# A change to a kernel

A Trainium2 kernel in raw Bass for eight cores. Each change is traced through the code before it is run; then its result is given, and at the end why.

## The inputs

From the reference program:

~~~python
kernel_name = 'mk_recurrent_d1_jaxref_1024_9f5075'
def setup_inputs(seed: int = 0):
    np.random.seed(seed)
    _w = jnp.asarray
    def _L0_attn_setup():
        import jax, jax.numpy as jnp
        import numpy as np
        DECAY_MIN = 0.9
        DECAY_MAX = 0.999
        def _reference_tuple_inner(x, Wq, Wk, Wv, Wo, bo, Wg, bg, decay_param):
            B, L, D = x.shape
            M = Wq.shape[1]
            decay = DECAY_MIN + jax.nn.sigmoid(decay_param) * (DECAY_MAX - DECAY_MIN)
            q = x @ Wq
            k = x @ Wk
            v = x @ Wv
            gates = jax.nn.sigmoid(x @ Wg + bg)[..., 0]
            S0 = jnp.zeros((B, M, M), x.dtype)
            def scan_fn(S, inp):
                q_t, k_t, v_t, g_t = inp
                gk = k_t * g_t[:, None]
                gv = v_t * g_t[:, None]
                S = decay * S + gk[:, :, None] * gv[:, None, :]
                out_t = jnp.einsum('bd,bde->be', q_t, S)
                return (S, out_t)
            S_final, outs = jax.lax.scan(scan_fn, S0, (q.transpose(1, 0, 2), k.transpose(1, 0, 2), v.transpose(1, 0, 2), gates.T))
            outs = outs.transpose(1, 0, 2)
            y = outs @ Wo + bo
            return (y, S_final)
        key = jax.random.key(seed)
        ks = jax.random.split(key, 6)
        B, L, D, M = (8, 4096, 1024, 64)
        s = 0.02
        return {'x': jax.random.normal(ks[0], (B, L, D), jnp.float32), 'Wq': jax.random.normal(ks[1], (D, M), jnp.float32) * s, 'Wk': jax.random.normal(ks[2], (D, M), jnp.float32) * s, 'Wv': jax.random.normal(ks[3], (D, M), jnp.float32) * s, 'Wo': jax.random.normal(ks[4], (M, D), jnp.float32) * s, 'bo': jnp.zeros((D,), jnp.float32), 'Wg': jax.random.normal(ks[5], (D, 1), jnp.float32) * s, 'bg': jnp.zeros((1,), jnp.float32), 'decay_param': jnp.full((1,), 0.5, jnp.float32)}
    _L0_attn_in = _L0_attn_setup()
    def _L0_ffn_setup():
        import jax, jax.numpy as jnp
        import numpy as np
        DIM = 1024
        HIDDEN = 3072
        SCALE = 1.0 / 127.0
        def _dequant(w_int, dtype):
            return w_int.astype(dtype) * jnp.asarray(SCALE, dtype)
        key = jax.random.key(seed)
        k_x, k_g, k_u, k_d = jax.random.split(key, 4)
        x = jax.random.normal(k_x, (4, 2048, DIM), dtype=jnp.float32)
        w_gate = jax.random.randint(k_g, (HIDDEN, DIM), -127, 128, dtype=jnp.int32)
        w_up = jax.random.randint(k_u, (HIDDEN, DIM), -127, 128, dtype=jnp.int32)
        w_down = jax.random.randint(k_d, (DIM, HIDDEN), -127, 128, dtype=jnp.int32)
        return {'x': x, 'w_gate': w_gate, 'w_up': w_up, 'w_down': w_down}
    _L0_ffn_in = _L0_ffn_setup()
    _d = {
        "L0_attn_x": _L0_attn_in["x"],
        "L0_attn_Wq": _L0_attn_in["Wq"],
        "L0_attn_Wk": _L0_attn_in["Wk"],
        "L0_attn_Wv": _L0_attn_in["Wv"],
        "L0_attn_Wo": _L0_attn_in["Wo"],
        "L0_attn_bo": _L0_attn_in["bo"],
        "L0_attn_Wg": _L0_attn_in["Wg"],
        "L0_attn_bg": _L0_attn_in["bg"],
        "L0_attn_decay_param": _L0_attn_in["decay_param"],
        "L0_ffn_w_gate": _L0_ffn_in["w_gate"],
        "L0_ffn_w_up": _L0_ffn_in["w_up"],
        "L0_ffn_w_down": _L0_ffn_in["w_down"],
    }
    _x0 = _d["L0_attn_x"]
    _d["L0_attn_x"] = jax.random.normal(jax.random.fold_in(jax.random.key(seed), 1), (4, 4096, 1024), dtype=_x0.dtype)
    del _x0
    return _d
~~~

## The kernel

This version passes the check below. Parts that the changes do not touch are left out, as marked.

~~~python
import numpy as np
import ml_dtypes
from contextlib import ExitStack
import concourse.bass as bass
import concourse.mybir as mybir
from concourse.bass_utils import run_bass_kernel_spmd
F32 = mybir.dt.float32
F16 = mybir.dt.float16
BF16 = mybir.dt.bfloat16
I32 = mybir.dt.int32
AF = mybir.ActivationFunctionType
OP = mybir.AluOpType
D = 1024
M = 64
H = 3072
N = 2048
NH = N // 2
NCH = N // 128
HCH = NCH // 2
NDC = D // 128
NHC = H // 128
WC = 194
NXS = 4
NGU = 5
NPAIR = NHC // 2
NCST = 64 + 192 + 4 + NCH + 2
QS = float(np.float32(1.0 / 127.0))
HS = 2.0 ** -7
EPS = 1e-5
DECAY_MIN, DECAY_MAX = 0.9, 0.999
SIDE = ("tr", "cw", "kvg", "qkT", "px", "S0", "score", "recur")
PLAIN = [(0, 0), (1, 0), (0, 1), (1, 1)]
DSEQ = [(0, 1), (0, 5), (0, 2), (0, 6), (1, 1), (0, 7), (0, 3), (0, 4), (1, 5), (1, 6), (1, 2), (1, 7), (1, 3), (1, 4)]
# ... lines 34 to 36 left out
    for k, (P, m) in enumerate(DSEQ[28 * half:28 * half + 28]):
        p = P % 4
        sums = lambda *which: [("SD", (P + 1, i)) for i in which] if p < 3 else []
# ... lines 40 to 79 left out
def stage_order():
# ... lines 81 to 133 left out
    hooks = {0: [("recur", 4)], 1: [("score", 5), ("mask", 5)], 4: [("recur", 5), ("score", 6), ("mask", 6)],
             6: [("recur", 6), ("score", 7), ("mask", 7)], 8: [("recur", 7)]}
    hook = lambda k: hooks.setdefault(k, [])
    at = (7, 8, 9, 11, 12, 13, 15, 16)
    normed = [k + 2 for k in at]
# ... lines 139 to 175 left out
def build_nc():
    nc = bass.Bass("TRN2", target_bir_lowering=False)
    xpfm = nc.dram_tensor("xpfm", [8, 128, NDC * 256], F32, kind="ExternalInput").ap()
    xtm = nc.dram_tensor("xtm", [N, D], F32, kind="ExternalInput").ap()
    wall = nc.dram_tensor("wall", [128, NDC * WC], F32, kind="ExternalInput").ap()
    wob = nc.dram_tensor("wob", [M + 1, D], F32, kind="ExternalInput").ap()
    wgu = nc.dram_tensor("wgu", [NHC, 128, 2048], I32, kind="ExternalInput").ap()
    wdt = nc.dram_tensor("wdt", [NHC, 128, 1024], I32, kind="ExternalInput").ap()
    cst = nc.dram_tensor("cst", [128, NCST], F32, kind="ExternalInput").ap()
    out = nc.dram_tensor("out", [N, D], F32, kind="ExternalOutput").ap()
    order = stage_order()
    with ExitStack() as stack:
        E_ = stack.enter_context
        sb = lambda name, shape, dt: E_(nc.sbuf_tensor(name, shape, dt))
# ... lines 190 to 234 left out
        xp = [t[:].bitcast(BF16) for t in xr]
        sg = [sg_all[:, 512 * i:512 * i + 512] for i in range(3)]
        id16 = con[:, 0:64].bitcast(F16)
        idb, tril, mean_w = (con[:, 64 * i:64 * i + 64].bitcast(BF16) for i in range(1, 4))
# ... lines 239 to 241 left out
        bank = [E_(nc.psum_tensor(f"bank{i}", [128, 512], F32)) for i in range(8)]
        W_A, W_B, W_D = bank[4:6], bank[0:2], bank[2:4]
        sem = lambda name: E_(nc.semaphore(name))
# ... lines 245 to 247 left out
        ld_x = [sem(f"ld_x{i}") for i in range(8)]
        ld_xp = [sem(f"ld_xp{i}") for i in range(2)]
        ld_gate = [sem(f"ld_gate{i}") for i in range(NGU)]
        ld_up = [sem(f"ld_up{i}") for i in range(NGU)]
        ld_wd = [sem(f"ld_wd{i}") for i in range(2)]
        ld_tc = [sem(f"ld_tc{i}") for i in range(3)]
        ld_res = [sem(f"ld_res{i}") for i in range(2)]
        st_out = [sem(f"st_out{i}") for i in range(2)]
        pe_cw = sem("pe_cw")
        pe_tr = sem("pe_tr")
        pe_kvg = sem("pe_kvg")
        pe_qkT = sem("pe_qkT")
        pe_px = sem("pe_px")
        pe_S0 = sem("pe_S0")
        pe_score = sem("pe_score")
        pe_recur = sem("pe_recur")
        pe_gate = sem("pe_gate")
        pe_up = sem("pe_up")
        pe_m1 = sem("pe_m1")
        pe_m2 = sem("pe_m2")
        pe_m3 = sem("pe_m3")
        pe_m4 = sem("pe_m4")
        pe_m5 = sem("pe_m5")
        pe_m6 = sem("pe_m6")
        pe_m7 = sem("pe_m7")
        pe_wo = sem("pe_wo")
        pe_dprod = sem("pe_dprod")
        act_norm = sem("act_norm")
        act_xnT = sem("act_xnT")
        act_qkT = sem("act_qkT")
        act_pxsq = sem("act_pxsq")
        act_silu = sem("act_silu")
        act_seed = sem("act_seed")
        act_final = sem("act_final")
        act_dseed = sem("act_dseed")
        dve_const = sem("dve_const")
        dve_dcy = sem("dve_dcy")
        dve_cw = sem("dve_cw")
        dve_bst = sem("dve_bst")
        dve_mv = sem("dve_mv")
        dve_ve = sem("dve_ve")
        dve_xnT = sem("dve_xnT")
        dve_kvg = sem("dve_kvg")
        dve_zn = sem("dve_zn")
        dve_gate = sem("dve_gate")
        dve_kvs = sem("dve_kvs")
        dve_su = sem("dve_su")
        dve_px = sem("dve_px")
        dve_pstep = sem("dve_pstep")
        dve_pve = sem("dve_pve")
        dve_pzn = sem("dve_pzn")
        dve_kvp = sem("dve_kvp")
        dve_S0 = sem("dve_S0")
        dve_mask = sem("dve_mask")
        dve_state = sem("dve_state")
# ... lines 303 to 320 left out
        def x_tile(i):
            if 4 <= i < 8:
                return wd[:, (i + 4) * 2048:(i + 5) * 2048].bitcast(F32)
            return xs[i % NXS][:]
        def x_landed(i):
            return (ld_x[i], 16) if i < 8 else (ld_x[i % NXS], 16 * (i // NXS))
        def xnT_by_act(i):
            return i in (1, 6) or i >= 8
        def xnT_done(i):
            if xnT_by_act(i):
                return act_xnT, sum(xnT_by_act(j) for j in range(i + 1))
            return dve_xnT, sum(not xnT_by_act(j) for j in range(i + 1))
        def read_out(stage, i):
            if stage == "tr":
                return xnT_done(i)
            sem_of = {"cw": dve_cw, "kvg": dve_kvg, "qkT": act_qkT, "px": dve_px, "S0": dve_S0,
                      "score": dve_mask, "recur": dve_state}
            return sem_of[stage], i + 1
        side_bank, side_free, at = {}, {}, [None, None]
        for n, unit in enumerate(u for u in order if u[0] in SIDE and not (u[0] == "tr" and u[1] < 8)):
            side_bank[unit] = bank[6 + n % 2]
            if at[n % 2]:
# ... lines 343 to 346 left out
        def gu_loads(idx):
            return 16 * (idx // NGU + 1)
        def hcols(hc, n0, n):
            return slice(hc * NH + n0, hc * NH + n0 + n)
        DGROUP = ((0, 0), (1, 1), (0, 1), (1, 0))
        def dprod(P, m):
            return DSEQ.index((P, m)) + 1
        spare = [SD_home[0][:, 1536:2048], SD_home[1][:, 1536:2048], S_w[1][:, 512:1024], S_w[3][:, 512:1024]]
        def TD_home(half, i, d, n):
            if i == 1:
                return wd_cols(d, 1, n)
            if half == 0:
                if i == 2:
                    return xnT[:, d * 512:(d + n) * 512]
                if i == 3 and d >= 8:
                    return spare[d - 8]
                return gu[(4 + d // 4) % NGU if i == 3 else 1 + d // 4][:, d % 4 * 512:(d % 4 + n) * 512]
# ... lines 364 to 369 left out
        def TD_copy(i, d):
            return bass.AP(hT, 2 * d * NH + (i - 2) * 256, [[NHC * NH, 128], [NH, 2], [1, 256]])
        def TD_copied(P, i):
            return (i == 2 and P in (2, 3)) or (i in (3, 4) and P == 3)
        def wd_cols(hc, dh, n):
            if n == 1:
                return wd[:, hc * 1024 + dh * 512:hc * 1024 + dh * 512 + 512]
            return bass.AP(wd, hc * 1024 + dh * 512, [[NHC * 1024, 128], [1024, n], [1, 512]])
        def td_done(half, i):
            return ((6, 9, 12, 15), (6, 21, 24, 27))[half][i - 1]
        def sd_done(P, i):
            return 18 * (P // 4) + 4 * (P % 4) + 2 + i
        def SD_chunks(i, d, n):
            if i < 3:
                return SD_home[i - 1][:, d * 128:(d + n) * 128]
            return S_w[(2 if i == 3 else 0) + d // 8][:, d % 8 * 128:(d % 8 + n) * 128]
        def res_added(f):
            return (pool_res, f + 1) if f < 16 else (dve_res, f - 15)
        D_A, D_B, D_D = bank[4:6], bank[0], bank[2]
        D_WO = [bank[1], bank[3], bank[1], bank[3]]
        block = stack.enter_context(nc.Block())
        @block.tensor
        def _(pe):
            def gate(k):
# ... lines 394 to 402 left out
                for dc in range(NDC):
                    mm = pe.matmul(out=bank[2 * (k % 3)][:], lhsT=gu[hc % NGU][:, dc * 128:(dc + 1) * 128],
                                   rhs=xnT[:, dc * NH + nh * 512:dc * NH + nh * 512 + 512],
                                   start=(dc == 0), stop=(dc == NDC - 1))
                mm.then_inc(pe_gate, 1)
            def up(k):
                hc, nh = PLAIN[k]
                if nh == 0:
                    pe.wait_ge(ld_up[hc % NGU], gu_loads(hc))
                for dc in range(NDC):
                    mm = pe.matmul(out=bank[2 * (k % 3) + 1][:],
                                   lhsT=gu[hc % NGU][:, 1024 + dc * 128:1024 + (dc + 1) * 128],
                                   rhs=xnT[:, dc * NH + nh * 512:dc * NH + nh * 512 + 512],
                                   start=(dc == 0), stop=(dc == NDC - 1))
                mm.then_inc(pe_up, 1)
            def product(out, weight, moving, start):
                for d in range(4):
                    mm = pe.matmul(out=out[:], lhsT=weight(d), rhs=moving(d), start=(start and d == 0),
                                   stop=(d == 3), skip_group_check=True)
                return mm
            def win(k):
                g, q = k // 4, k % 4
                w, half, first = g - 1, g // NPAIR, g in (1, NPAIR)
                buf = [gu[(2 * g + i) % NGU] for i in range(2)]
                A = lambda m, r, c: lambda d: buf[r - 1][:, m * 1024 + (4 * c - 4 + d) * 128:
                                                         m * 1024 + (4 * c - 3 + d) * 128]
                B = lambda r, c: lambda d: xnT[:, (4 * r - 4 + d) * NH + (c - 1) * 512:
                                               (4 * r - 4 + d) * NH + c * 512]
                S = lambda i, m: lambda d: S_w[i - 1][:, m * 512 + d * 128:m * 512 + (d + 1) * 128]
                T = lambda i: lambda d: T_w[i - 1][:, d * 512:(d + 1) * 512]
                if q == 0:
# ... lines 434 to 436 left out
                    else:
                        pe.wait_ge(act_silu, 4 * g)
                    product(W_A[0], A(0, 1, 1), B(1, 1), True).then_inc(pe_m1, 1)
                    product(W_D[0], S(1, 0), T(1), True).then_inc(pe_m5, 1)
                    if g == NPAIR:
                        pe.wait_ge(act_final, 16)
                        pe.wait_ge(dve_sg, 16)
                    else:
                        pe.wait_ge(dve_h, 4 * g)
                    product(W_A[1], A(1, 1, 1), B(1, 1), True).then_inc(pe_m1, 1)
                    product(W_D[1], S(1, 1), T(1), True).then_inc(pe_m5, 1)
                elif q == 1:
                    pe.wait_ge(dve_S, 4 * w + 2)
                    pe.wait_ge(act_seed, 4 * w + 1)
                    product(W_A[0], S(2, 0), T(2), False).then_inc(pe_m6, 1)
                    product(W_B[0], A(0, 1, 2), B(2, 1), False).then_inc(pe_m2, 1)
                    pe.wait_ge(act_seed, 4 * w + 3)
                    product(W_A[1], S(2, 1), T(2), False).then_inc(pe_m6, 1)
                    product(W_B[1], A(1, 1, 2), B(2, 1), False).then_inc(pe_m2, 1)
                elif q == 2:
                    if first:
                        pe.wait_ge(dve_S, 4 * w + 4)
                    pe.wait_ge(dve_add, 4 * w + 1)
                    product(W_A[0], S(3, 0), T(3), False).then_inc(pe_m7, 1)
                    product(W_D[0], S(4, 0), B(2, 2), False).then_inc(pe_m3, 1)
                    pe.wait_ge(dve_add, 4 * w + 2)
                    product(W_A[1], S(3, 1), T(3), False).then_inc(pe_m7, 1)
                else:
                    if first:
                        pe.wait_ge(dve_T, 4 * half + 4)
                    pe.wait_ge(dve_add, 4 * w + 3)
                    product(W_A[0], A(0, 2, 2), T(4), False).then_inc(pe_m4, 1)
                    product(W_D[1], S(4, 1), B(2, 2), False).then_inc(pe_m3, 1)
                    pe.wait_ge(dve_add, 4 * w + 4)
                    product(W_A[1], A(1, 2, 2), T(4), False).then_inc(pe_m4, 1)
            def dproduct(out, h, w, start, d0=0, d1=12):
                for d in range(d0, d1):
                    mm = pe.matmul(out=out[:], lhsT=h(d), rhs=w(d), start=(start and d == 0),
                                   stop=(d == 11), skip_group_check=True)
                return mm
            def wo_product(P, n):
                r, dh = DGROUP[n]
                f, c = 4 * P + n, 2 * P + r
                if f == 0:
                    pe.wait_ge(ld_wo, 16)
                if f >= 2:
                    pe.wait_ge(dve_sg, f - 1)
                pe.wait_ge(dve_state, c + 1)
                pe.matmul(out=D_WO[n][:], lhsT=outsa[:, c % 8 * 128:(c % 8 + 1) * 128],
                          rhs=wo[:, dh * 512:(dh + 1) * 512], start=True, stop=True).then_inc(pe_wo, 1)
            def dp(P, m):
                half, p = P // 4, P % 4
                hblk = lambda r, c: lambda d: hT[:, hcols(12 * (c - 1) + d, (2 * p + r - 1) * 128, 128)]
                wblk = lambda r: lambda d: wd_cols(12 * (r - 1) + d, r - 1, 1)
                B21 = lambda d: wd_cols(12 + d, 0, 1)
                sums = lambda i: lambda d: SD_chunks(i, d, 1)
                tsum = lambda i: lambda d: TD_copy(i, d) if TD_copied(P, i) else TD_home(half, i, d, 1)
                A = D_A[p % 2]
                if m == 1:
                    if p == 0:
                        pe.wait_ge(act_silu, 4 * NPAIR * (half + 1))
                    elif p >= 2:
                        pe.wait_ge(act_final, 4 * P - 4)
                    if P == 0:
                        pe.wait_ge(ld_wd[0], 16 * 12)
                        pe.wait_ge(ld_wd[1], 16 * 12)
                    mm = dproduct(A, hblk(1, 1), wblk(1), True)
                elif m == 5:
                    if p == 0:
                        pe.wait_ge(dve_h, 4 * NPAIR * (half + 1))
                        pe.wait_ge(dve_TD, td_done(half, 1))
                    else:
                        pe.wait_ge(act_final, 4 * P - 1)
                    pe.wait_ge(dve_SD, sd_done(P, 1))
                    mm = dproduct(D_D, sums(1), tsum(1), True)
                elif m == 6:
                    pe.wait_ge(act_dseed, 2 * P + 1)
                    if p == 0:
                        pe.wait_ge(dve_TD, td_done(half, 2))
                    elif P == 2:
                        pe.wait_ge(ld_tc[0], 16)
                    pe.wait_ge(dve_SD, sd_done(P, 2))
                    mm = dproduct(A, sums(2), tsum(2), False)
                elif m == 2:
                    pe.wait_ge(act_dseed, 2 * P + 1)
                    mm = dproduct(D_B, hblk(1, 2), B21, False)
                elif m == 7:
                    pe.wait_ge(dve_dadd, 2 * P + 1)
                    if p == 0:
                        pe.wait_ge(dve_TD, td_done(half, 3))
                    elif P == 3:
                        pe.wait_ge(ld_tc[1], 16 * 6)
                    pe.wait_ge(dve_SD, sd_done(P, 3))
                    mm = dproduct(A, sums(3), tsum(3), False)
                elif m == 3:
                    pe.wait_ge(dve_SD, sd_done(P, 4))
                    mm = dproduct(D_D, sums(4), wblk(2), False)
                else:
                    pe.wait_ge(dve_dadd, 2 * P + 2)
                    if p == 0:
                        pe.wait_ge(dve_TD, td_done(half, 4))
                    elif P == 3:
                        pe.wait_ge(ld_tc[2], 16 * 3)
                    dproduct(A, hblk(2, 2), tsum(4), False, 0, 6)
                    wo_product(P, 3)
                    mm = dproduct(A, hblk(2, 2), tsum(4), False, 6, 12)
                mm.then_inc(pe_dprod, 1)
            pe.wait_ge(ld_const, 16)
            for stage, i in order:
                ps = side_bank.get((stage, i))
                if (stage, i) in side_free:
                    pe.wait_ge(*side_free[stage, i])
                if stage == "warm":
                    for n in range(i):
                        pe.matmul(out=bank[7][:, 0:384], lhsT=idb, rhs=kbf, start=True, stop=True)
                elif stage == "tr":
                    if 4 <= i < 8:
                        pe.wait_ge(*xnT_done(i - 2))
                    pe.wait_ge(act_norm, i + 1)
                    for dc in range(NDC):
                        mm = pe.transpose(out=ps.bitcast(F16)[:, dc * 128:(dc + 1) * 128],
                                          in_=xnt[i % 2][:, dc * 128:(dc + 1) * 128],
                                          identity=id16)
                    mm.then_inc(pe_tr, 1)
                elif stage == "cw":
                    for dc in range(NDC):
                        mm = pe.matmul(out=ps[:, 0:129], lhsT=mean_w,
                                       rhs=wa[:, dc * WC:dc * WC + 129],
                                       start=(dc == 0), stop=(dc == NDC - 1))
                    mm.then_inc(pe_cw, 1)
                elif stage == "kvg":
                    if i == 0:
                        pe.wait_ge(ld_wa, 16)
                    pe.wait_ge(*xnT_done(i))
                    for dc in range(NDC):
                        c0 = dc * NH + (i % 8) * 128
                        mm = pe.matmul(out=ps[:, 0:WC], lhsT=xnT[:, c0:c0 + 128],
                                       rhs=wa[:, dc * WC:(dc + 1) * WC],
                                       start=(dc == 0), stop=(dc == NDC - 1))
                    mm.then_inc(pe_kvg, 1)
                elif stage == "qkT":
                    c = i % 8
# ... lines 579 to 583 left out
                elif stage == "px":
# ... lines 585 to 592 left out
                    for dc in range(NDC):
                        mm = pe.matmul(out=ps[:, 130:131], lhsT=xpsq[i % 2][:, dc * 128:(dc + 1) * 128],
                                       rhs=wa[:, 129:130],
                                       start=(dc == 0), stop=(dc == NDC - 1))
                    mm.then_inc(pe_px, 1)
                elif stage == "S0":
                    pe.wait_ge(dve_kvp, 2)
                    for cc in range(NCH):
                        mm = pe.matmul(out=ps[:, 0:M], lhsT=kvp[:, cc * 128:(cc + 1) * 128],
                                       rhs=kvp[:, cc * 128 + 64:(cc + 1) * 128],
                                       start=(cc == 0), stop=(cc == NCH - 1))
                    mm.then_inc(pe_S0, 1)
                elif stage == "score":
                    c = i % 8
# ... lines 607 to 609 left out
                    pe.matmul(out=ps[:, 0:128], lhsT=qkT[:, c * 256 + 128:(c + 1) * 256],
                              rhs=qkT[:, c * 256:c * 256 + 128],
                              start=True, stop=True).then_inc(pe_score, 1)
                elif stage == "recur":
                    c = i % 8
# ... lines 615 to 621 left out
                    pe.matmul(out=ps[:, 0:128], lhsT=kvs[:, c * 128 + 64:(c + 1) * 128 + 64], rhs=pt[i % 2][:],
                              start=True, stop=False)
                    pe.matmul(out=ps[:, 0:128], lhsT=S_bf[i % 2][:],
                              rhs=qkT[:, c * 256:c * 256 + 128], start=False, stop=True)
                    pe.matmul(out=ps[:, 128:192], lhsT=kvs[:, c * 128:(c + 1) * 128],
                              rhs=kvs[:, c * 128 + 64:(c + 1) * 128],
                              start=True, stop=True).then_inc(pe_recur, 1)
                elif stage == "gate":
                    gate(i)
# ... lines 631 to 636 left out
                elif stage == "wo":
                    wo_product(*i)
        @block.vector
        def _(v):
            def B_blk(r, c):
                return bass.AP(xnT, (4 * r - 4) * NH + (c - 1) * 512, [[NDC * NH, 128], [NH, 4], [1, 512]])
            def A_blk(g, r, c):
                return bass.AP(gu[(2 * g + r - 1) % NGU], (4 * c - 4) * 128,
                               [[2048, 128], [1024, 2], [1, 512]])
            def wait_weights(g, r):
                idx = 2 * g + r - 1
                v.wait_ge(ld_gate[idx % NGU], gu_loads(idx))
                v.wait_ge(ld_up[idx % NGU], gu_loads(idx))
            def S1(g):
                wait_weights(g, 1)
                wait_weights(g, 2)
                v.tensor_tensor(out=S_w[0][:], in0=A_blk(g, 2, 1), in1=A_blk(g, 2, 2),
                                op=OP.add).then_inc(dve_S, 1)
            def S2(g):
                v.wait_ge(dve_S, 4 * (g - 1) + 1)
                v.tensor_tensor(out=S_w[1][:], in0=S_w[0][:], in1=A_blk(g, 1, 1),
                                op=OP.subtract).then_inc(dve_S, 1)
            def S3(g):
                v.tensor_tensor(out=S_w[2][:], in0=A_blk(g, 1, 1), in1=A_blk(g, 2, 1),
                                op=OP.subtract).then_inc(dve_S, 1)
            def S4(g):
                v.wait_ge(dve_S, 4 * (g - 1) + 2)
                v.tensor_tensor(out=S_w[3][:], in0=A_blk(g, 1, 2), in1=S_w[1][:],
                                op=OP.subtract).then_inc(dve_S, 1)
            def h_of(g, r, c, up, silu):
                v.scalar_tensor_tensor(out=hT[:, hcols((2 * g + r - 1) % NHC, (c - 1) * 512, 512)],
                                       in0=up, scalar=QS * HS, in1=silu, op0=OP.mult,
                                       op1=OP.mult).then_inc(dve_h, 1)
            def h_blk(P, r, c, d, n):
                return bass.AP(hT, (12 * (c - 1) + d) * NH + (2 * (P % 4) + r - 1) * 128,
                               [[NHC * NH, 128], [NH, n], [1, 128]])
            def SD_1(P, d, n):
                v.tensor_tensor(out=SD_chunks(1, d, n), in0=h_blk(P, 2, 1, d, n), in1=h_blk(P, 2, 2, d, n),
                                op=OP.add).then_inc(dve_SD, 1)
            def SD_2(P, d, n):
                v.tensor_tensor(out=SD_chunks(2, d, n), in0=SD_chunks(1, d, n), in1=h_blk(P, 1, 1, d, n),
                                op=OP.subtract).then_inc(dve_SD, 1)
            def SD_3(P):
                for d, n in ((0, 8), (8, 4)):
                    op = v.tensor_tensor(out=SD_chunks(3, d, n), in0=h_blk(P, 1, 1, d, n), in1=h_blk(P, 2, 1, d, n),
                                         op=OP.subtract)
                op.then_inc(dve_SD, 1)
            def SD_4(P):
                v.wait_ge(dve_SD, sd_done(P, 2))
                for d, n in ((0, 8), (8, 4)):
                    op = v.tensor_tensor(out=SD_chunks(4, d, n), in0=h_blk(P, 1, 2, d, n), in1=SD_chunks(2, d, n),
                                         op=OP.subtract)
                op.then_inc(dve_SD, 1)
            def SD_sum(P, i):
                if i == 1:
                    v.wait_ge(pe_dprod, dprod(P - 1, 5))
                    SD_1(P, 0, 12)
                elif i == 2:
                    v.wait_ge(pe_dprod, dprod(P - 1, 6))
                    v.wait_ge(dve_SD, sd_done(P, 1))
                    SD_2(P, 0, 12)
                elif i == 3:
                    if P % 4:
                        v.wait_ge(pe_dprod, dprod(P - 1, 7))
                    else:
                        v.wait_ge(pe_m3, 2 * (NPAIR * (P // 4 + 1) - 1))
                    SD_3(P)
                else:
                    if P % 4:
                        v.wait_ge(pe_dprod, dprod(P - 1, 3))
                    SD_4(P)
            def TD_sum(half, i, n):
# ... lines 709 to 730 left out
                        op = v.tensor_tensor(out=TD_home(half, 3, d, c), in0=TD_home(half, 2, d, c),
                                             in1=wd_cols(d, 0, c), op=OP.subtract)
                    op.then_inc(dve_TD, 1)
                else:
                    v.wait_ge(pe_m4, 2 * (NPAIR * (half + 1) - 1))
                    d, c = 4 * n, 4
                    v.tensor_tensor(out=TD_home(half, 4, d, c), in0=wd_cols(12 + d, 0, c), in1=TD_home(half, 2, d, c),
                                    op=OP.subtract).then_inc(dve_TD, 1)
            def add_C12(P):
                v.wait_ge(act_dseed, 2 * P + 2)
                v.wait_ge(pe_dprod, dprod(P, 6))
                v.tensor_tensor(out=D_D[:], in0=D_A[P % 2][:], in1=m5[P % 2][:], op=OP.add).then_inc(dve_dadd, 1)
            def add_C22(P):
                v.wait_ge(pe_dprod, dprod(P, 7))
                v.tensor_tensor(out=m5[P % 2][:], in0=D_A[P % 2][:], in1=m5[P % 2][:],
                                op=OP.add).then_inc(dve_dadd, 1)
            def dfin(P, n):
                r, dh = DGROUP[n]
                f, chunk, cols = 4 * P + n, 2 * P + r, slice(dh * 512, (dh + 1) * 512)
                if f == 31:
                    v.wait_ge(pe_wo, 32)
                    v.wait_ge(ld_res[r], 16 * 8)
                    parts = [slice(0, 256), slice(256, 512)]
                    for k, part in enumerate(parts):
                        v.wait_ge(act_final, 32 + k)
                        v.tensor_tensor(out=sg[f % 3][:, part], in0=sg[f % 3][:, part], in1=D_WO[n][:, part],
                                        op=OP.mult).then_inc(dve_sg, 1)
                    for k, part in enumerate(parts):
                        v.wait_ge(dve_sg, 32 + k)
                        v.tensor_tensor(out=xr[r][:, dh * 512:(dh + 1) * 512][:, part], in0=sg[f % 3][:, part],
                                        in1=xr[r][:, dh * 512:(dh + 1) * 512][:, part],
                                        op=OP.add).then_inc(dve_res, 1)
                    return
                v.wait_ge(act_final, f + 1)
                v.wait_ge(pe_wo, f + 1)
                v.tensor_tensor(out=sg[f % 3], in0=sg[f % 3], in1=D_WO[n][:], op=OP.mult).then_inc(dve_sg, 1)
                if P >= 4:
                    v.wait_ge(ld_res[r], 16 * (chunk // 2 + 1))
                    v.wait_ge(dve_sg, f + 1)
                    v.tensor_tensor(out=xr[r][:, cols], in0=sg[f % 3], in1=xr[r][:, cols],
                                    op=OP.add).then_inc(dve_res, 1)
            def T_sum(half, i):
                out, in0, in1 = ((T_w[0], B_blk(1, 2), B_blk(1, 1)), (T_w[1], B_blk(2, 2), T_w[0]),
                                 (T_w[2], B_blk(2, 2), B_blk(1, 2)), (T_w[3], B_blk(2, 1), T_w[1]))[i]
                if i in (1, 3):
                    v.wait_ge(dve_T, 4 * half + (1 if i == 1 else 2))
                v.tensor_tensor(out=out, in0=in0, in1=in1, op=OP.subtract).then_inc(dve_T, 1)
            v.memset(econst[:], float(np.exp(-1.0)))
            v.memset(outsa[M:M + 1, :], 1.0)
            v.memset(mhalf[:], -0.5).then_inc(dve_const, 1)
            for stage, i in order:
                ps = side_bank.get((stage, i))
                if stage == "stats":
                    v.wait_ge(*x_landed(i))
                    v.bn_stats(out=bst[i % 2][:, 0:6], in_=x_tile(i)[:, 0:512])
# ... lines 786 to 790 left out
                    v.tensor_scalar(out=ve[:, i:i + 1], in0=mv[:, 2 * i + 1:2 * i + 2], scalar1=EPS,
                                    scalar2=None, op0=OP.add).then_inc(dve_ve, 1)
                elif stage == "ev" and not xnT_by_act(i):
                    v.wait_ge(pe_tr, i + 1)
                    v.tensor_copy(out=bass.AP(xnT, (i % 8) * 128, [[NDC * NH, 128], [NH, NDC], [1, 128]]),
# ... lines 796 to 824 left out
                elif stage == "gates_1":
                    hs = slice(8 * i, 8 * i + 8)
                    v.wait_ge(pool_e, i + 1)
                    v.tensor_scalar(out=e8[2][:], in0=e8[1][:], scalar1=1.0, scalar2=None,
# ... lines 829 to 836 left out
                elif stage in ("kvs_v", "kvs_k"):
                    to_s = lambda c0: bass.AP(kvs, c0, [[HCH * 128 + 64, 128], [128, HCH], [1, 64]])
                    of_qkv = lambda c0: bass.AP(qkv, c0, [[HCH * 192, 128], [192, HCH], [1, 64]])
                    per_token = lambda t: bass.AP(t, 8 * i, [[NCH, 128], [1, HCH], [0, 64]])
                    if stage == "kvs_v":
                        v.wait_ge(dve_gate, 3 * i + 3)
# ... lines 843 to 859 left out
                elif stage == "px_gates_0":
                    sums = bass.AP(su, 0, [[2 * NCH, 128], [2, NCH]])
                    squares = bass.AP(su, 1, [[2 * NCH, 128], [2, NCH]])
                    v.wait_ge(dve_px, NCH)
                    v.tensor_scalar(out=t16[0][:], in0=sums, scalar1=1.0 / D, scalar2=None,
                                    op0=OP.mult).then_inc(dve_pstep, 1)
                    v.wait_ge(dve_pstep, 1)
# ... lines 867 to 921 left out
                elif stage == "h":
# ... lines 923 to 925 left out
                    v.scalar_tensor_tensor(out=hT[:, hcols(hc, nh * 512, 512)],
                                           in0=bank[2 * (i % 3) + 1][:], scalar=QS * HS,
                                           in1=sg[i % 2], op0=OP.mult,
                                           op1=OP.mult).then_inc(dve_h, 1)
                elif stage == "TS_0":
# ... lines 931 to 946 left out
                elif stage == "S_half":
                    if i == 0:
                        v.wait_ge(pe_dprod, dprod(3, 3))
                        S1(NPAIR)
                        S2(NPAIR)
# ... lines 952 to 954 left out
                elif stage == "win":
# ... lines 956 to 958 left out
                    if q == 1:
# ... lines 960 to 965 left out
                        v.wait_ge(pe_m2, 2 * w + 2)
                        h_of(g, 1, 1, W_B[1][:], sg[0])
                    elif q == 2:
                        for m in range(2):
# ... lines 970 to 972 left out
                    elif q == 3:
# ... lines 974 to 977 left out
                        v.wait_ge(dve_add, 4 * w + 4)
                        h_of(g, 2, 2, m5[1][:], sg[1])
                        v.wait_ge(act_silu, 4 * g + 3)
                        v.wait_ge(pe_m3, 2 * w + 2)
                        h_of(g, 1, 2, W_D[1][:], sg[2])
                        v.wait_ge(act_silu, 4 * g + 4)
                        v.wait_ge(pe_m4, 2 * w + 2)
                        h_of(g, 2, 1, W_A[1][:], sg[0])
                        if following:
                            S2(g + 1)
# ... lines 988 to 991 left out
                elif stage == "SD_early":
                    P, k = i
                    if k == 1:
                        if P == 0:
                            v.wait_ge(pe_px, NCH)
                        else:
                            v.wait_ge(pe_dprod, 28)
                        v.wait_ge(dve_h, 4 * (NPAIR * (P // 4 + 1) - 2))
                        SD_1(P, 0, 8)
                    else:
                        if P == 0:
                            v.wait_ge(pe_S0, 1)
                        v.wait_ge(dve_SD, 18 * (P // 4) + 1)
                        SD_2(P, 0, 8)
                elif stage == "SD_late":
                    P, k = i
                    if k == 1:
                        v.wait_ge(dve_h, 4 * NPAIR * (P // 4 + 1))
                        SD_1(P, 8, 4)
                    else:
                        v.wait_ge(dve_SD, 18 * (P // 4) + 3)
                        SD_2(P, 8, 4)
                elif stage == "SD":
                    SD_sum(*i)
                elif stage == "addD":
                    add_C12(i)
                elif stage == "addM":
                    add_C22(i)
                elif stage == "dfin":
                    dfin(*i)
        @block.scalar
        def _(s):
            def dsilu(P, n):
                f = 4 * P + n
                if n == 1:
                    s.wait_ge(dve_dadd, 2 * P + 2)
                else:
                    s.wait_ge(pe_dprod, dprod(P, (2, 0, 3, 4)[n]))
                if f >= 3:
                    s.wait_ge(*res_added(f - 3))
                if f == 31:
                    for part in (slice(0, 256), slice(256, 512)):
                        s.activation(out=sg[f % 3][:, part], in_=D_A[P % 2][:, part], func=AF.Silu,
                                     scale=QS / HS).then_inc(act_final, 1)
                    return
                s.activation(out=sg[f % 3], in_=(D_B, m5[P % 2], D_D, D_A[P % 2])[n][:], func=AF.Silu,
                             scale=QS / HS).then_inc(act_final, 1)
            s.dma_start(out=con[:], in_=cst).then_inc(ld_const, 16)
            s.wait_ge(dve_const, 1)
            s.activation(out=tscr[:], in_=mhalf[:], func=AF.Silu)
            for stage, i in order:
                ps = side_bank.get((stage, i))
                if stage == "norm":
                    s.wait_ge(pool_nb, i + 1)
                    if i >= 2:
                        s.wait_ge(pe_tr, i - 1)
                    s.activation(out=xnt[i % 2], in_=x_tile(i), func=AF.Identity,
                                 scale=rs[:, i:i + 1], bias=nb[:, i:i + 1]).then_inc(act_norm, 1)
                elif stage == "ev" and xnT_by_act(i):
                    s.wait_ge(pe_tr, i + 1)
                    if i == 8:
                        s.wait_ge(pe_dprod, dprod(1, 6))
                        s.wait_ge(ld_tc[0], 16)
                    s.activation(out=bass.AP(xnT, (i % 8) * 128, [[NDC * NH, 128], [NH, NDC], [1, 128]]),
                                 in_=side_bank["tr", i].bitcast(F16)[:], func=AF.Copy).then_inc(act_xnT, 1)
                elif stage == "qkT":
                    c = i % 8
                    s.wait_ge(pe_qkT, i + 1)
                    s.activation(out=qkT[0:M, c * 256:(c + 1) * 256], in_=ps.bitcast(BF16)[0:M, 0:256],
                                 func=AF.Copy).then_inc(act_qkT, 1)
                elif stage == "px_sq":
                    t = i // 2
                    if i % 2 == 0:
# ... lines 1065 to 1067 left out
                    s.activation(out=xpsq[i % 2], in_=xp[t % 2][:, i % 2 * 1024:i % 2 * 1024 + 1024],
                                 func=AF.Square).then_inc(act_pxsq, 1)
                elif stage == "plain":
                    s.wait_ge(pe_gate, i + 1)
                    if i >= 2:
                        s.wait_ge(dve_h, i - 1)
                    s.activation(out=sg[i % 2], in_=bank[2 * (i % 3)][:], func=AF.Silu,
                                 scale=QS).then_inc(act_silu, 1)
                elif stage == "win":
                    g, q = i // 4, i % 4
                    w = g - 1
                    if q == 0:
                        for m in range(2):
                            if g == NPAIR and m == 1:
                                s.wait_ge(dve_sg, 15)
                            s.wait_ge(pe_m1, 2 * w + m + 1)
                            s.activation(out=W_B[m][:], in_=W_A[m][:],
                                         func=AF.Copy).then_inc(act_seed, 1)
                            s.wait_ge(pe_m5, 2 * w + m + 1)
                            s.activation(out=m5[m][:], in_=W_D[m][:],
                                         func=AF.Copy).then_inc(act_seed, 1)
                    elif q == 1:
                        if g == NPAIR:
                            s.wait_ge(*res_added(15))
                        s.wait_ge(pe_m2, 2 * w + 1)
                        s.activation(out=sg[0], in_=W_B[0][:], func=AF.Silu,
                                     scale=QS).then_inc(act_silu, 1)
                    elif q == 2:
                        s.wait_ge(dve_add, 4 * w + 3)
                        s.activation(out=sg[1], in_=m5[0][:], func=AF.Silu,
                                     scale=QS).then_inc(act_silu, 1)
                        s.wait_ge(pe_m3, 2 * w + 1)
                        s.activation(out=sg[2], in_=W_D[0][:], func=AF.Silu,
                                     scale=QS).then_inc(act_silu, 1)
                    else:
                        s.wait_ge(pe_m4, 2 * w + 1)
                        s.activation(out=sg[0], in_=W_A[0][:], func=AF.Silu,
                                     scale=QS).then_inc(act_silu, 1)
                elif stage == "dB":
                    s.wait_ge(pe_dprod, dprod(i, 1))
                    if i > 0:
                        s.wait_ge(act_final, 4 * i - 3)
                    s.activation(out=D_B[:], in_=D_A[i % 2][:], func=AF.Copy).then_inc(act_dseed, 1)
                elif stage == "dm5":
                    s.wait_ge(pe_dprod, dprod(i, 5))
                    s.activation(out=m5[i % 2][:], in_=D_D[:], func=AF.Copy).then_inc(act_dseed, 1)
                elif stage == "dsilu":
                    dsilu(*i)
                elif stage == "x_load" and i >= 12:
                    s.wait_ge(act_norm, i - NXS + 1)
                    s.dma_start(out=x_tile(i), in_=xtm[i * 128:(i + 1) * 128, :]).then_inc(x_landed(i)[0], 16)
                elif stage == "tcopy_act":
                    s.wait_ge(pe_dprod, dprod(0, 4))
                    s.dma_start(out=bass.AP(hT, 0, [[NHC * NH, 128], [NH, 24], [1, 256]]),
                                in_=TD_home(0, 2, 0, 12)).then_inc(ld_tc[0], 16)
        @block.gpsimd
        def _(g):
            def load_gate(idx):
                g.dma_start(out=gu[idx % NGU][:, 0:1024],
                            in_=wgu[idx % NHC][:, 0:1024]).then_inc(ld_gate[idx % NGU], 16)
            def load_up(idx):
                g.dma_start(out=gu[idx % NGU][:, 1024:2048],
                            in_=wgu[idx % NHC][:, 1024:2048]).then_inc(ld_up[idx % NGU], 16)
            for stage, i in order:
# ... lines 1132 to 1190 left out
                elif stage == "gu_pre":
                    if i == 24:
                        g.wait_ge(pe_dprod, dprod(2, 7))
                        g.wait_ge(ld_tc[1], 16 * 6)
                    elif i == 26:
                        g.wait_ge(pe_dprod, dprod(2, 4))
                        g.wait_ge(ld_tc[2], 16 * 3)
                    load_gate(i)
# ... lines 1199 to 1222 left out
        def _(y):
            for stage, i in order:
# ... lines 1225 to 1250 left out
                elif stage == "tcopy":
                    y.wait_ge(pe_dprod, dprod(i, 4))
                    homes = {1: [(0, 4), (4, 4), (8, 1), (9, 1), (10, 1), (11, 1)], 2: [(0, 4), (4, 4), (8, 4)]}[i]
                    for d, n in homes:
# ... lines 1255 to 1259 left out
_CACHE = {}
def _get_nc():
    if "nc" not in _CACHE:
        nc = build_nc()
        nc.finalize()
        _CACHE["nc"] = nc
    return _CACHE["nc"]
# ... lines 1267 to 1310 left out
    for core in range(8):
# ... lines 1312 to 1334 left out
    for core in range(8):
# ... lines 1336 to 1339 left out
~~~

## The check

Each version is built for the chip and then run in the instruction-level simulator with its race detector on. The run must end, and the outputs must be finite and agree with the reference within bounds. A version can fail by a data race, a semaphore race, a deadlock, NaN or inf, wrong values, a read of memory that it has not written, or a refusal by the build. The simulator fills memory that was never written with NaN and refuses most reads of bytes that still belong to an earlier tile.

## Change 1, to the kernel above

~~~diff
--- before.py
+++ after.py
@@ -272,6 +272,7 @@
         pe_m7 = sem("pe_m7")
         pe_wo = sem("pe_wo")
         pe_dprod = sem("pe_dprod")
+        pe_last = sem("pe_last")
         act_norm = sem("act_norm")
         act_xnT = sem("act_xnT")
         act_qkT = sem("act_qkT")
@@ -471,7 +472,7 @@
                     product(W_A[1], A(1, 2, 2), T(4), False).then_inc(pe_m4, 1)
             def dproduct(out, h, w, start, d0=0, d1=12):
                 for d in range(d0, d1):
-                    mm = pe.matmul(out=out[:], lhsT=h(d), rhs=w(d), start=(start and d == 0),
+                    mm = pe.matmul(out=out, lhsT=h(d), rhs=w(d), start=(start and d == 0),
                                    stop=(d == 11), skip_group_check=True)
                 return mm
             def wo_product(P, n):
@@ -500,7 +501,7 @@
                     if P == 0:
                         pe.wait_ge(ld_wd[0], 16 * 12)
                         pe.wait_ge(ld_wd[1], 16 * 12)
-                    mm = dproduct(A, hblk(1, 1), wblk(1), True)
+                    mm = dproduct(A[:], hblk(1, 1), wblk(1), True)
                 elif m == 5:
                     if p == 0:
                         pe.wait_ge(dve_h, 4 * NPAIR * (half + 1))
@@ -508,7 +509,7 @@
                     else:
                         pe.wait_ge(act_final, 4 * P - 1)
                     pe.wait_ge(dve_SD, sd_done(P, 1))
-                    mm = dproduct(D_D, sums(1), tsum(1), True)
+                    mm = dproduct(D_D[:], sums(1), tsum(1), True)
                 elif m == 6:
                     pe.wait_ge(act_dseed, 2 * P + 1)
                     if p == 0:
@@ -516,10 +517,10 @@
                     elif P == 2:
                         pe.wait_ge(ld_tc[0], 16)
                     pe.wait_ge(dve_SD, sd_done(P, 2))
-                    mm = dproduct(A, sums(2), tsum(2), False)
+                    mm = dproduct(A[:], sums(2), tsum(2), False)
                 elif m == 2:
                     pe.wait_ge(act_dseed, 2 * P + 1)
-                    mm = dproduct(D_B, hblk(1, 2), B21, False)
+                    mm = dproduct(D_B[:], hblk(1, 2), B21, False)
                 elif m == 7:
                     pe.wait_ge(dve_dadd, 2 * P + 1)
                     if p == 0:
@@ -527,19 +528,27 @@
                     elif P == 3:
                         pe.wait_ge(ld_tc[1], 16 * 6)
                     pe.wait_ge(dve_SD, sd_done(P, 3))
-                    mm = dproduct(A, sums(3), tsum(3), False)
+                    mm = dproduct(A[:], sums(3), tsum(3), False)
                 elif m == 3:
                     pe.wait_ge(dve_SD, sd_done(P, 4))
-                    mm = dproduct(D_D, sums(4), wblk(2), False)
+                    mm = dproduct(D_D[:], sums(4), wblk(2), False)
                 else:
                     pe.wait_ge(dve_dadd, 2 * P + 2)
                     if p == 0:
                         pe.wait_ge(dve_TD, td_done(half, 4))
                     elif P == 3:
                         pe.wait_ge(ld_tc[2], 16 * 3)
-                    dproduct(A, hblk(2, 2), tsum(4), False, 0, 6)
-                    wo_product(P, 3)
-                    mm = dproduct(A, hblk(2, 2), tsum(4), False, 6, 12)
+                    if P == 7:
+                        for k in range(2):
+                            part = slice(256 * k, 256 * k + 256)
+                            mm = dproduct(A[:, part], hblk(2, 2), lambda d: tsum(4)(d)[:, part], False)
+                            if k == 0:
+                                mm.then_inc(pe_last, 1)
+                                wo_product(P, 3)
+                    else:
+                        dproduct(A[:], hblk(2, 2), tsum(4), False, 0, 6)
+                        wo_product(P, 3)
+                        mm = dproduct(A[:], hblk(2, 2), tsum(4), False, 6, 12)
                 mm.then_inc(pe_dprod, 1)
             pe.wait_ge(ld_const, 16)
             for stage, i in order:
@@ -755,7 +764,6 @@
                         v.wait_ge(act_final, 32 + k)
                         v.tensor_tensor(out=sg[f % 3][:, part], in0=sg[f % 3][:, part], in1=D_WO[n][:, part],
                                         op=OP.mult).then_inc(dve_sg, 1)
-                    for k, part in enumerate(parts):
                         v.wait_ge(dve_sg, 32 + k)
                         v.tensor_tensor(out=xr[r][:, dh * 512:(dh + 1) * 512][:, part], in0=sg[f % 3][:, part],
                                         in1=xr[r][:, dh * 512:(dh + 1) * 512][:, part],
@@ -1025,12 +1033,16 @@
                 f = 4 * P + n
                 if n == 1:
                     s.wait_ge(dve_dadd, 2 * P + 2)
+                elif f == 31:
+                    s.wait_ge(pe_last, 1)
                 else:
                     s.wait_ge(pe_dprod, dprod(P, (2, 0, 3, 4)[n]))
                 if f >= 3:
                     s.wait_ge(*res_added(f - 3))
                 if f == 31:
-                    for part in (slice(0, 256), slice(256, 512)):
+                    for k, part in enumerate((slice(0, 256), slice(256, 512))):
+                        if k == 1:
+                            s.wait_ge(pe_dprod, dprod(7, 4))
                         s.activation(out=sg[f % 3][:, part], in_=D_A[P % 2][:, part], func=AF.Silu,
                                      scale=QS / HS).then_inc(act_final, 1)
                     return
~~~

### Trace

1. The hunks, in order.
 - New semaphore `pe_last`.
 - `dproduct` passes `out=out` in place of `out=out[:]`.
 - The calls for m = 1, 5, 6, 2, 7 and 3 pass `A[:]`, `D_D[:]` or `D_B[:]` themselves.
 - The last branch (m = 4): for `P == 7` there are two column passes of twelve matmuls over `A[:, 0:256]` and `A[:, 256:512]`. `pe_last` and `wo_product(7, 3)` come after the first pass. Other P keep the 6 + 6 form.
 - `dfin`, f = 31: the loop header between multiply and add is gone, so the order is mult 0, add 0, mult 1, add 1 on `sg[1]`, bank 3 and `xr[1]`.
 - `dsilu`, f = 31: it waits for `pe_last` 1 first, and for `pe_dprod` `dprod(7, 4)` only before part 1.

2. `pe_last`. Who increments and waits? `mm.then_inc(pe_last, 1)` runs once, at P = 7, k = 0. The only wait is `s.wait_ge(pe_last, 1)`. One increment meets one value, and nothing clears it. The printed semaphores number 77 with the arrays, under the 256 on the core, of which some are reserved. Closed.

3. `out=out`. Every caller of `dproduct` now has to pass an access pattern. The six plain calls pass `[:]`, the 6 + 6 calls pass `A[:]`, and the new ones pass `A[:, part]`. `product` is a separate function and still has `out[:]` on tensors. No caller is missed in the printed text.

4. Operands of the new matmuls. `part` is `slice(0, 256)`, then `slice(256, 512)`. The moving operand is `tsum(4)(d)[:, part]`. `TD_copied(7, 4)` is false, since it asks for P == 3, so this is `TD_home(1, 4, d, 1)[:, part]`. The half-1 return is left out. The old code used that value as a 512-column moving operand, and the shape of its access pattern cannot be read here. The lambda closes over `part`, but `dproduct` calls it inside the same trip, so late binding does no harm.

5. Accumulation. Does splitting the columns lose a partial sum? A for P = 7 is `D_A[1]`, bank 5. The only matmul with `start` true is d = 0 of m = 1, over all 512 columns. Products 6 and 7 add to it with start false. In the last branch `start` is False, so no zero region is cleared. Each column still gets twelve additions, d = 0..11. The `stop` flag comes at d = 11 of each pass, and `skip_group_check=True` is set. The values are the same.

6. `pe_dprod` at P = 7. `mm` after the loop is the last matmul of k = 1, which carries `mm.then_inc(pe_dprod, 1)`. At k = 0 the same name carried `pe_last`, on a different instruction. The count for (7, 4) still rises once.

7. Can the new order of PE waits lock? Between the passes `wo_product(7, 3)` has f = 31, so it waits for `dve_sg` 30 and `dve_state` 16. `dve_sg` 30 comes from `dfin` f = 29, which needs `act_final` 30, the Silu of n = 1. That Silu waits for `dve_dadd` 16, which this branch has already passed. No wait there needs the second pass. ACT's first part needs `pe_last`, before the call. Its second part needs `pe_dprod` of (7, 4), and PE needs nothing from ACT's part 0 to reach it. There is no cycle in the printed waits; the queue positions in `stage_order` are partly left out.

8. `dfin` f = 31. `dve_sg` is 31 after f = 0..30.
 - k = 0: wait for `act_final` 32, mult makes `dve_sg` 32, wait for 32, add makes `dve_res` 16.
 - k = 1: wait for `act_final` 33, mult makes 33, wait for 33, add makes 17.
 
 The same-engine read-after-write still has its semaphore: `v.wait_ge(dve_sg, 32 + k)` stands between the multiply and the add of one part. The removed line is only a loop header, so no wait went with it. Totals for `dve_res` are unchanged, so stores counting on 16 and 17 meet the same increments.

9. `dsilu` f = 31, the output. `sg[31 % 3]` is `sg[1]`, last used by f = 28. `res_added(28)` is `dve_res` 13, still waited for before part 0. DVE works on columns 0:256 of `sg[1]` while ACT writes 256:512; these are disjoint SBUF bytes, each guarded by `act_final`. Closed by `v.wait_ge(act_final, 32 + k)`.

10. `dsilu` f = 31, the input. Part 0 reads `D_A[1][:, 0:256]`, bank 5, after `pe_last` 1. The bytes are final by then, since `pe_last` is on the twelfth matmul and the Trainium skill's TensorE page has matmuls completing in program order. But what does PE do next? It issues one matmul into bank 3 (`D_WO[3]`), then twelve into `D_A[1][:, 256:512]`, which is the same bank 5 on the same 128 partitions. Does anything hold these behind ACT's read? The lines between are `wo_product(P, 3)` and the k = 1 `dproduct`. The waits there are `dve_sg` 30 and `dve_state` 16, neither depending on `act_final` 32. No `act_final` wait is placed before k = 1. So PE's writes and ACT's read of bank 5 are unordered.

11. Is this a real overlap or only a different range of columns? Columns 0:256 and 256:512 are disjoint bytes. The Trainium skill's PSUM page says two engines on one bank and quadrant at once raise `PSUM_COLLISION`, even on disjoint columns, with a TensorE write against a ScalarE read among the measured pairs, and that colliding reads mostly come back wrong. It asks for guarding by bank and quadrant, not by address.

12. Can timing keep them apart? From the ScalarE and PSUM cycle rates a 256-column read out of PSUM lasts about (172 + 256) / 1.2 ≈ 357 ns. Between `pe_last` and the second pass PE has one 512-column matmul, about 216 ns, if `dve_sg` 30 is already there. The second pass then takes twelve times roughly 109 ns. ACT is likely idle by then: `dsilu` n = 2 waits for product 3, which precedes product 4 in `DSEQ`, and the first pass takes about 1.3 µs. So ACT starts part 0 as `pe_last` rises, and PE enters bank 5 before that read ends. A late `dve_sg` 30 could hide it, but nothing enforces that.

13. Was the old form exposed too? It waited for `pe_dprod` of (7, 4) before either part, so all PE writes of bank 5 were complete. The moved wait is what opened the conflict. Part 1 still has that wait, so its read of 256:512 is ordered.

14. DVE's reads of bank 3 in `dfin` f = 31 sit behind `v.wait_ge(pe_wo, 32)`, and PE writes nothing more there in the printed tail. That bank is safe.

15. Weighing. Accumulation, counts and waits hold, and no cycle shows. The one fault is the unordered pair on bank 5: ACT reading columns 0:256 while PE accumulates into 256:512. It is not a shared byte, so a check by bytes alone would let it go, and the numbers would then come out right. A check by bank would report it as a conflict near the end of the run. The forecast is a data race of the PSUM-bank kind, with a pass as the main alternative.

Verdict before the run: it fails with a data race (chance of passing: 30 in 100).

### Result

The version failed with a data race.

~~~text
PsumBankConflict: PSUM bank conflict (core 0): Activation READ(bank5) and the earlier PE WRITE(bank5) both use PSUM bank 5, partitions 0-31, and nothing orders them: the earlier instruction is PE instruction #2734 and engine Activation is only synchronized with PE instructions through #2721.
Prior Instruction I-3396 :  PE Matmult out=[dt.float32@bank5_set+256:[[512, 128], [1, 256]]] in=[dt.float16@gu2_set+1792:[[2048, 128], [1, 256]], dt.float16@hT_set+24448:[[24576, 128], [1, 128]]] start_tensor_calc=False stop_tensor_calc=True tile_size=(128, 128) tile_position=(0, 0)  update:S[pe_dprod]++1
Current Instruction I-5640 : ACT Activation out=[dt.float32@sg_all_set+512:[[1536, 128], [1, 256]]] in=[dt.float32@bank5_set:[[512, 128], [1, 256]], 0, 1.0078740119934082, 0] func=ActivationFunctionType.Silu  update:S[act_final]++1
~~~

## Trying a fix

Step 10 found it. PE #2734 is the second pass's twelfth matmul (`bank5_set+256`, `pe_dprod`). The ACT read from column 0 into `sg[1]` is part 0, synchronized through #2721, the `pe_last` matmul. PE needs an `act_final` 32 wait before the second pass.

~~~diff
--- before.py
+++ after.py
@@ -546,4 +546,5 @@
                                 mm.then_inc(pe_last, 1)
                                 wo_product(P, 3)
+                                pe.wait_ge(act_final, 32)
                     else:
                         dproduct(A[:], hblk(2, 2), tsum(4), False, 0, 6)
~~~

`act_final` stands at 31 after f = 30, so 32 is part 0's Silu, and the second pass now writes bank 5 only after that read. Part 0 needs `pe_last`, already issued, and `dve_res` 13, which f = 28 supplies; only part 1 needs the second pass, so no cycle shows. DVE's part 0 work may still overlap that pass. The left-out queue order and a hidden fault in the tail remain as risks, both small. Chance of passing: 90 in 100.

The patched version passed the check.

The run confirms that a PE wait for `act_final` 32 removes the reported conflict and that no deadlock or second fault shows under the check; the patched version was not run on a chip. The patch cures the fault. It gives up the overlap of part 0's Silu with the second pass. DVE's part 0 multiply and add, and ACT's separate wait for part 1, stay as the change set them.

## Why change 1 failed

The rule that decides the case is in the message and on the Trainium skill's PSUM page: two engines on one bank and quadrant need ordering, whatever the columns.

Before the change, both Silu parts stood behind the wait on `pe_dprod` of (7, 4), so every PE write of that bank was complete first.

On a chip a PE write against a ScalarE read at disjoint columns of one bank and quadrant at once raises `PSUM_COLLISION` and can spoil the read, so a run is exposed to harm.

The trace in hindsight. The forecast of a data race was right. Steps 10 and 11 decided it, and both hold. The result settles step 15's doubt whether the check goes by bytes or by bank. Step 12's timing is an estimate that no run tested. Steps 4 and 7 left `TD_home` and `stage_order` open as unprinted; the message shows a 256-column moving operand in `gu2_set`, so the slice was accepted, and the patched version ran to its end with the left-out order.

To carry over. When a PSUM result is split by columns so that ScalarE or VectorE can start on the first part early, check that the matmuls of the later part go to another bank or wait for that read; disjoint columns of one bank and quadrant do not separate them.
